# A change to a kernel

A Trainium2 kernel in Tile for eight cores. Each change is traced through the code before it is run; then its result is given, and at the end why.

## The inputs

From the reference program:

~~~python
kernel_name = 'mk_audio_tower_d1_tok_audfeat512_r4_853c15'
~~~

The reference program's inputs, by name, type and shape, before any split over the cores:

~~~text
x: bfloat16 [8, 64, 1000]
L0_tok_W1: bfloat16 [202, 808]
L0_tok_b1: bfloat16 [808]
L0_tok_W2: bfloat16 [808, 128]
L0_tok_b2: bfloat16 [128]
L0_attn_A: bfloat16 [32, 32]
L0_attn_B: bfloat16 [32, 128]
L0_attn_C: bfloat16 [128, 32]
L0_attn_D: bfloat16 [128]
L0_attn_log_dt: bfloat16 [128]
L0_attn_W_out: bfloat16 [128, 128]
L0_attn_b_out: bfloat16 [128]
L0_ffn_Wuz: bfloat16 [256, 128]
L0_ffn_buz: bfloat16 [256]
L0_ffn_Wwz: bfloat16 [256, 256]
L0_ffn_bwz: bfloat16 [256]
L0_ffn_Wur: bfloat16 [256, 128]
L0_ffn_bur: bfloat16 [256]
L0_ffn_Wwr: bfloat16 [256, 256]
L0_ffn_bwr: bfloat16 [256]
L0_ffn_Wu: bfloat16 [256, 128]
L0_ffn_bu: bfloat16 [256]
L0_ffn_Ww: bfloat16 [256, 256]
L0_ffn_bw: bfloat16 [256]
L0_ffn_Wo: bfloat16 [128, 256]
L0_ffn_bo: bfloat16 [128]
~~~

## The kernel

This version passes the check below. Parts that the changes do not touch are left out, as marked.

~~~python
import numpy as np
import ml_dtypes
import concourse.bass as bass
import concourse.tile as tile
from concourse import mybir
from concourse.masks import make_identity
DT = mybir.dt
AF = mybir.ActivationFunctionType
OP = mybir.AluOpType
ET = mybir.EngineType
F32, F16, BF = DT.float32, DT.float16, DT.bfloat16
L = 320
CHUNKS = [(0, 8), (8, 12), (12, 18), (18, 28), (28, 48), (48, 88), (88, 128), (128, 192), (192, 256), (256, 320)]
PARTS = [(0, 64), (64, 128), (128, 256), (256, 320)]
NDBL = 11
PI = float(np.pi)
def _mu(n, a=3e-6):
    out = []
    for _ in range(n):
        out.append(2 / (1 + a))
        r = (1 - a) / (1 + a)
        a = 1 - r * r
    return out
def input_shard_spec():
    return {"x": (("core_a", "core_b", "hbm"), None, None)}
# ... lines 26 to 28 left out
    ph = 2 * np.pi * ((n * k) % 200) / 200
# ... lines 30 to 40 left out
def kernel(tc, ins, outs):
    nc = tc.nc
    from contextlib import ExitStack
    with ExitStack() as es:
        sb = es.enter_context(tc.sbuf_pool(name="sb", bufs=1))
        def T(shape, dt, name):
            return sb.tile(shape, dt, name=name)
        mm = nc.tensor.matmul
        V, A_, G = nc.vector, nc.scalar, nc.gpsimd
# ... lines 50 to 60 left out
        w2 = T([101, 8, 128], BF, "w2")
# ... lines 62 to 68 left out
        boP = T([128, 128], BF, "boP")
        ab16, an16 = T([102, L], F16, "ab16"), T([101, L], F16, "an16")
        ones = T([128, 128], BF, "ones")
# ... lines 72 to 75 left out
        idt, id16, id32 = T([128, 128], BF, "idt"), T([128, 128], F16, "id16"), T([32, 32], F32, "id32")
# ... lines 77 to 113 left out
        U = pk.tile([128, 512], F32, name="U")
        X = pk.tile([128, 512], F32, name="X")
        pro = ExitStack()
        pp = pro.enter_context(tc.psum_pool(name="pp", bufs=1))
        pR, pP, pRE, pIM, pH0, pH1 = [pp.tile([128, 512], F32, name="q" + n) for n in ("R", "P", "RE", "IM", "H0", "H1")]
        PB, gates = {}, []
        def swap():
            pro.close()
            ps = es.enter_context(tc.psum_pool(name="ps", bufs=1))
            for k in "rcz":
                b = ps.tile([128, 2, 512], F32, name="g" + k)
                gates.append(b)
                PB[k] = (b[:, 0, :], b[:, 1, :])
        plan = []
        def op(eng, dur, fn, r, w, pr, rel=0.0):
            plan.append((eng, dur, fn, tuple(r.split()), tuple(w.split()), pr, rel))
        e, dts, mh = T([128, 128], F32, "e"), T([128, 1], F32, "dts"), T([128, 1], F32, "mh")
# ... lines 131 to 141 left out
        AX = mybir.AxisListType.X
        V.memset(AbT[:], 0.0)
        V.memset(BbT[:], 0.0)
        def vop(dur, fn, r, w, pr=0, rel=0.0):
            op("DVE", dur, fn, r, w, pr, rel)
        def pop(dur, fn, r, w, pr=0, rel=0.0):
            op("PE", dur, fn, r, w, pr, rel)
        def aop(dur, fn, r, w, pr=0, rel=0.0):
            op("ACT", dur, fn, r, w, pr, rel)
        def gop(dur, fn, r, w, pr=0, rel=0.0):
            op("POOL", dur, fn, r, w, pr, rel)
# ... lines 153 to 163 left out
        bx = X[:, 0:16].bitcast(F16)
        vop(0.085, lambda: V.tensor_scalar(I2[:], id32[:], 2.0, None, op0=OP.mult), "id32", "I2", 3)
        for k in range(1, NDBL + 1):
            gop(0.1, lambda k=k: G.tensor_scalar(cI[:, k, :], id32[:], float(1 - mu[k]), None, op0=OP.mult), "id32", f"cI{k}", 3, 10.6)
        vop(0.146, lambda: V.tensor_scalar(Mq[:], M[:], Dr[:, 0:1], None, op0=OP.mult), "M Dr", "Mq")
        vop(0.1, lambda: V.transpose(MqT[:], Mq[:]), "Mq", "MqT")
        pop(0.107, lambda: mm(qR, MqT[:], MqT[:], start=True, stop=True), "MqT", "qR")
        vop(0.1, lambda: V.scalar_tensor_tensor(Rm[0][:], qR, -mu[0] / 32, id32[:], op0=OP.mult, op1=OP.add), "qR id32", "R0")
        vop(0.1, lambda: V.tensor_tensor(Pm[0][:], Rm[0][:], id32[:], op=OP.add), "R0 id32", "P0")
        def upd(k):
            b = (k + 1) % 3
            pop(0.107, lambda: mm(qP, Rm[b][:], Pm[k % 2][:], start=True, stop=True), f"R{b} P{k % 2}", "qP")
            vop(0.102, lambda: V.tensor_tensor(Pm[1 - k % 2][:], qP, Pm[k % 2][:], op=OP.add), f"qP P{k % 2}", f"P{1 - k % 2}")
        def dbl(k):
            a, b = k % 3, (k + 1) % 3
            pop(0.107, lambda: mm(qR, Rm[a][:], Rm[a][:], start=True, stop=True), f"R{a}", "qR")
            if k > 0:
                upd(k - 1)
            vop(0.102, lambda: V.scalar_tensor_tensor(Rm[b][:], qR, mu[k + 1], cI[:, k + 1, :], op0=OP.mult, op1=OP.add), f"qR cI{k + 1}", f"R{b}")
        for k in range(NDBL):
            dbl(k)
        upd(NDBL - 1)
        P = Pm[NDBL % 2]
        pn = f"P{NDBL % 2}"
        pB = pR[:, 64:96]
        pop(0.107, lambda: mm(qR, Mq[:], P[:], start=True, stop=True), "Mq " + pn, "qR")
        pop(0.107, lambda: mm(qP, P[:], Mq[:], start=True, stop=True), "Mq " + pn, "qP")
        vop(0.098, lambda: V.tensor_scalar(Xm[:], qR, gain, None, op0=OP.mult), "qR", "Xm")
        vop(0.098, lambda: V.tensor_scalar(XT[:], qP, gain, None, op0=OP.mult), "qP", "XT")
        pop(0.107, lambda: mm(qR, MqT[:], Xm[:], start=True, stop=True), "MqT Xm", "qR")
        vop(0.102, lambda: V.tensor_tensor(Zm[:], I2[:], qR, op=OP.subtract), "I2 qR", "Zm")
        pop(0.107, lambda: mm(qP, Zm[:], XT[:], start=True, stop=True), "Zm XT", "qP")
        vop(0.098, lambda: V.tensor_copy(iT16[:, 0:32], qP), "qP", "iT")
        vop(0.158, lambda: V.scalar_tensor_tensor(AbT[:32, 0:32], qP, Dr2[:, 0:1], id32[:], op0=OP.mult, op1=OP.subtract), "qP Dr2 id32", "AbT")
        pop(0.107, lambda: mm(pR[:, 64:96], bs16[:], iT16[:, 0:32], start=True, stop=True), "bs iT", "qR", 3)
        vop(0.1, lambda: V.tensor_copy(BbT[:, 0:32], pR[:, 64:96]), "qR", "BbT", 3)
        xT = T([128, 2, 384], BF, "xT")
        xb = X[:, :].bitcast(BF)
        ub = U[:, :].bitcast(BF)
        g16 = T([101, 8, L], F16, "g16")
        h = T([128, 3, 128], F32, "h")
        hb2 = T([128, 3, 128], F32, "hb2")
        x1 = T([128, 3, 128], F16, "x1")
        x1T = T([128, 384], F16, "x1T")
        def layernorm(dst, src, nm, eng=None):
            n = src.shape[0]
            p0 = src.base_partition() if callable(src.base_partition) else src.base_partition
            st = T([128, 6], F32, "st" + nm)
            ag = T([128, 2], F32, "ag" + nm)
            rs = T([128, 1], F32, "rs" + nm)
            ve = T([128, 1], F32, "ve" + nm)
            sl = slice(p0, p0 + n)
            ops = [
                lambda: V.bn_stats(st[sl, :], src),
                lambda: V.bn_aggr(ag[sl, :], st[sl, :]),
                lambda: V.tensor_scalar(ve[sl, :], ag[sl, 1:2], 1e-5, None, op0=OP.add),
                lambda: G.tensor_tensor(rs[sl, :], ve[sl, :], nhalf[sl, :], op=OP.pow),
                lambda: (eng or V).tensor_scalar(dst, src, ag[sl, 0:1], rs[sl, 0:1], op0=OP.subtract, op1=OP.mult),
            ]
            return ops
        slices = ((0, 64), (64, L))
        f = {}
# ... lines 226 to 228 left out
        class Tok:
            def __init__(self, q):
                self.q = q
                self.a, self.b = slices[q]
                self.pr = (1, 2)[q]
                self.n = self.b - self.a
                self.RE, self.IM = ((pRE, pIM), (pH0, pH1))[q][0][:101, 0:self.n], ((pRE, pIM), (pH0, pH1))[q][1][:101, 0:self.n]
            def F(self, nm):
                return f[nm, self.q][:]
            def N(self, names):
                if self.q:
                    names = names.replace("pRE", "pH0").replace("pIM", "pH1")
                return " ".join(x if x in ("pRE", "pIM", "pH0", "pH1", "X", "tbl") else f"{x}.{self.q}" for x in names.split())
            def go(self, kind, dur, fn, r, w, rel=0.0, pr=None):
                op(kind, dur, fn, self.N(r), self.N(w), self.pr if pr is None else max(pr, 0), rel)
            def front(self):
                q, a, b, F, RE, IM, go = self.q, self.a, self.b, self.F, self.RE, self.IM, self.go
                n = self.n
                bk, bn, js = ((xb, "X", ((0, 0, 128),)), (ub, "U", ((0, 0, 128), (1, 128, 96), (2, 224, 96))))[q]
                def tr():
                    for j, o, g in js:
                        for kh in range(2):
                            nc.tensor.transpose(bk[:, kh * 320 + o:kh * 320 + o + g], x_sb[:g, j, kh * 128:kh * 128 + 128], idb[:g, :g])
                def dftmm(dst, i, c):
                    kh, j = c // 2, c % 2
                    mm(dst, dft[:, kh, j, i, :], xT[:, kh, a:b], start=(c == 0), stop=(c == 3))
# ... lines 255 to 263 left out
                go("DVE", 0.065 + self.n / 960, lambda: V.tensor_tensor(F("s"), F("re2"), F("im2"), op=OP.add), "re2 im2", "s")
                go("ACT", d, lambda: A_.activation(F("xa"), RE, AF.Abs), "pRE", "xa")
            def root(self):
                F, go = self.F, self.go
                d, dv = 0.095 + self.n / 1200, 0.065 + self.n / 960
                go("ACT", d, lambda: A_.activation(F("ls"), F("s"), AF.Ln, bias=tiny[:101, 0:1]), "s tbl", "ls")
                go("ACT", d - 0.045, lambda: A_.activation(F("r"), F("ls"), AF.Exp, scale=0.5), "ls tbl", "r")
                go("DVE", dv, lambda: V.tensor_tensor(F("den"), F("r"), F("xa"), op=OP.add), "r xa", "den")
                go("ACT", d - 0.045, lambda: A_.activation(F("ls"), F("den"), AF.Ln), "den tbl", "ls")
                go("ACT", d - 0.045, lambda: A_.activation(F("rec"), F("ls"), AF.Exp, scale=-1.0), "ls tbl", "rec")
            def mid(self):
                q, a, b, F, RE, IM, go = self.q, self.a, self.b, self.F, self.RE, self.IM, self.go
                d, dv, dp = 0.145 + self.n / 1200, 0.065 + self.n / 960, (0.23, 0.71)[q]
                go("ACT", d, lambda: A_.activation(F("sx"), RE, AF.Sign, bias=tiny[:101, 0:1]), "pRE", "sx", pr=1 + 2 * q)
                go("DVE", dv, lambda: V.tensor_tensor(F("iq"), IM, F("sx"), op=OP.mult), "pIM sx", "iq", pr=1 + 2 * q)
                go("DVE", dv, lambda: V.tensor_tensor(F("w"), F("iq"), F("rec"), op=OP.mult), "iq rec", "w")
                go("ACT", d, lambda: A_.activation(F("sy"), IM, AF.Sign, bias=tiny[:101, 0:1]), "pIM", "sy", pr=1 + 2 * q)
                go("POOL", dp, lambda: G.tensor_tensor(F("m"), F("sy"), F("sx"), op=OP.mult), "sx sy", "m", pr=1 + 2 * q)
                go("POOL", dp, lambda: G.tensor_tensor(F("q0"), F("sy"), F("m"), op=OP.subtract), "sy m", "q0", pr=1 + 2 * q)
                go("ACT", d - 0.05, lambda: A_.activation(ab16[0:101, a:b], F("r"), AF.Copy, scale=1.0 / 32), "r", "ab16", pr=1 + 2 * q)
            def arc(self):
                a, b, F, go = self.a, self.b, self.F, self.go
                d, dv = 0.095 + self.n / 1200, 0.065 + self.n / 960
                go("ACT", d, lambda: A_.activation(F("at"), F("w"), AF.Arctan), "w tbl", "at", pr=3 * self.q)
                go("DVE", dv, lambda: V.scalar_tensor_tensor(an16[:, a:b], F("q0"), PI / 4, F("at"), op0=OP.mult, op1=OP.add), "q0 at", "an16", pr=3 * self.q)
            def w1(self):
                a, b = self.a, self.b
                for m in range(8):
                    bi = m % 4
                    bn = ("pRE", "pIM", "U", "X")[bi]
                    pm = (pRE, pIM, U, X)[bi][:101, 0:b - a]
                    er = T([101, b - a], F32, f"er{m}")
                    op("PE", self.n * 2 / 1200, lambda m=m, pm=pm: w1mm(m, a, b, pm), "ab16.0 an16.0 w1b", bn, 1)
                    op("ACT", 0.05 + self.n / 1200, lambda pm=pm, er=er: w1erf(er[:], pm), bn + " tbl", f"er{m}", 1)
                    op("DVE", 0.065 + self.n / 960, lambda m=m, pm=pm, er=er: w1g(m, a, b, er[:], pm), f"er{m} {bn}", f"g{m}", 1)
        def w1mm(m, a, b, pm, parts=(0, 1)):
            if 0 in parts:
                mm(pm, w1a[:, m * 101:(m + 1) * 101], ab16[:, a:b], start=True, stop=False)
            if 1 in parts:
                mm(pm, w1b[:, m * 101:(m + 1) * 101], an16[:, a:b], start=False, stop=True)
        def w1erf(er, pm):
            A_.activation(er, pm, AF.Erf, scale=float(32 / np.sqrt(2)))
        def w1g(m, a, b, er, pm):
            V.scalar_tensor_tensor(g16[:, m, a:b], er, 1.0, pm, op0=OP.add, op1=OP.mult)
        class Part:
            def __init__(self, i):
                self.a, self.b = PARTS[i]
                self.j = self.a // 128
                self.o = self.j * 128
                self.p0, self.p1 = self.a - self.o, self.b - self.o
                self.sl = slice(self.p0, self.p1)
                self.ln = layernorm(x1[self.sl, self.j, :], h[self.sl, self.j, :], f"a{i}")
            def w2mm(self, ph, m):
                mm(ph[:self.p1, :], g16[:, m, self.o:self.b], w2[:, m, :], start=(m == 0), stop=(m == 7))
            def hop(self, ph):
                V.scalar_tensor_tensor(h[self.sl, self.j, :], ph[self.sl, :], 16.0, b2bc[self.sl, :], op0=OP.mult, op1=OP.add)
            def hbop(self):
                G.tensor_tensor(hb2[self.sl, self.j, :], h[self.sl, self.j, :], bobc[self.sl, :], op=OP.add)
            def tr(self, tb):
                mm(tb, x1[:self.p1, self.j, :], id16[:self.p1, self.sl], start=True, stop=True)
            def cp(self, tb):
                A_.activation(x1T[:, self.a:self.b], tb, AF.Copy)
            def uB(self):
                mm(U[:, self.a:self.b], BbT[:], x1T[:, self.a:self.b], start=False, stop=True, skip_group_check=True)
            def hb_mm(self, ps=X):
                mm(ps[:self.p1, 384:512], x1T[:, self.o:self.b], WDT[:], start=True, stop=True)
            def hb_add(self, ps=X):
                V.tensor_tensor(hb2[self.sl, self.j, :], ps[self.sl, 384:512], hb2[self.sl, self.j, :], op=OP.add)
        parts = [Part(i) for i in range(4)]
        def w2ln():
            p = parts[0]
            ph, tb = pRE[:, 384:512], U[:, 448:512]
            for m in range(8):
                op("PE", 0.107, lambda m=m: p.w2mm(ph, m), f"g{m} pRE", "pRE", 1, 17.0)
            op("DVE", 0.202, lambda: p.hop(ph), "pRE", "h0", 1)
            op("DVE", 0.202, p.ln[0], "h0", "st0", 1)
            op("POOL", 0.383, p.hbop, "h0", "hb0", 2)
            op("DVE", 0.075, p.ln[1], "st0", "ag0", 1)
            op("DVE", 0.069, p.ln[2], "ag0", "ve0", 1)
            op("POOL", 0.505, p.ln[3], "ve0", "rs0", 1)
            op("DVE", 0.256, p.ln[4], "rs0 ag0 h0", "x10", 1)
            op("PE", 0.107, lambda: p.tr(tb), "x10 id16", "U", 1)
            op("ACT", 0.105, lambda: p.cp(tb), "U", "xt0", 1)
        W = {k: T([128, 2, 256], BF, "W" + k) for k in "rzc"}
        UW = T([128, 3, 256], BF, "UW")
        WoT, wtT = T([128, 2, 128], BF, "WoT"), T([128, 128], BF, "wtT")
        WDT, WCT = T([128, 128], F16, "WDT"), T([128, 128], F16, "WCT")
        V.memset(WCT[:], 0.0)
        d32 = T([128, 1], F32, "d32")
        def wprep(k, rel):
            for ih in range(2):
                for oh in range(2):
                    op("PE", 0.107, lambda ih=ih, oh=oh: nc.tensor.transpose(xb[:, ih * 256 + oh * 128:ih * 256 + oh * 128 + 128], wn[k][:, oh, ih * 128:(ih + 1) * 128], idb), "", "X", 3, rel)
            for ih in range(2):
                op("ACT", 0.264, lambda ih=ih: A_.activation(W[k][:, ih, :], xb[:, ih * 256:(ih + 1) * 256], AF.Copy), "X", f"W{k}{ih}", 3)
        def uprep(rel):
            for i, k in enumerate("rzc"):
                for oh in range(2):
                    op("PE", 0.107, lambda i=i, k=k, oh=oh: nc.tensor.transpose(xb[:, i * 256 + oh * 128:i * 256 + oh * 128 + 128], un[k][:, oh, :], idb), "", "X", 3, rel)
            for i in range(3):
                op("ACT", 0.264, lambda i=i: A_.activation(UW[:, i, :], xb[:, i * 256:(i + 1) * 256], AF.Copy), "X", f"UW{i}", 3)
        def oprep(rel):
            for kh in range(2):
                op("PE", 0.107, lambda kh=kh: nc.tensor.transpose(xb[:, kh * 128:kh * 128 + 128], won[:, kh * 128:(kh + 1) * 128], idb), "", "X", 3, rel)
            op("PE", 0.107, lambda: nc.tensor.transpose(xb[:, 256:384], wout[:], idb), "", "X", 3, rel)
            op("ACT", 0.158, lambda: A_.activation(wtT[:], xb[:, 256:384], AF.Copy), "X", "wtT", 3)
            op("ACT", 0.264, lambda: A_.activation(WoT[:].rearrange("p a b -> p (a b)"), xb[:, 0:256], AF.Copy), "X", "WoT", 3)
            op("POOL", 0.124, lambda: G.tensor_copy(d32[:], d_bf[:]), "", "d32", 3, rel)
            op("PE", 0.107, lambda: mm(X[:32, 256:384], c_bf[:], wtT[:], start=True, stop=True), "wtT", "X", 3)
            op("POOL", 0.574, lambda: G.tensor_scalar(WDT[:], wtT[:], d32[:, 0:1], None, op0=OP.mult), "wtT d32", "WDT", 3)
            op("DVE", 0.198, lambda: V.tensor_copy(WCT[:32, :], X[:32, 256:384]), "X", "WCT", 3)
        t0, t1 = Tok(0), Tok(1)
# ... lines 376 to 402 left out
        def emit_plan():
# ... lines 404 to 406 left out
            for i, (eng, dur, fn, r, w, pr, rel) in enumerate(plan):
# ... lines 408 to 410 left out
                for x in w:
                    if x in lw:
                        deps[i].add((lw[x], 0))
                    for k in rd.get(x, ()):
                        if k != i:
                            deps[i].add((k, 0))
                for x in r:
                    rd.setdefault(x, []).append(i)
                for x in w:
                    lw[x] = i
                    rd[x] = []
            lat = {"PE": 0.197, "ACT": 0.165, "DVE": 0.145, "POOL": 0.2}
            end, free, order = {}, dict.fromkeys(lat, 0.0), []
            todo, last = list(range(n)), False
            while todo:
                cand = []
                for i in todo:
                    if all(d in end for d, _ in deps[i]):
                        eng, dur, fn, r, w, pr, rel = plan[i]
                        t = max([rel, free[eng]] + [end[d] + (0.0 if plan[d][0] == eng and (eng == "PE" or not raw) else lat[plan[d][0]] + (0.1 if pr else 0.0)) for d, raw in deps[i]])
                        cand.append((t, pr, i))
                t0, p0, i0 = min(cand)
                best = min((p, t, i) for t, p, i in cand if t <= t0 + 0.03 and plan[i][0] == plan[i0][0])
                p, t, i = best
                for t2, p2, i2 in cand:
                    if plan[i2][0] == plan[i][0] and p2 < p and p2 <= 1 and t2 < t + plan[i][1] - (0.1 if p2 == 0 else 0.2):
                        p, t, i = p2, t2, i2
                eng, dur = plan[i][0], plan[i][1]
                if eng == "PE":
                    small = plan[i][4][0] in ("qR", "qP")
                    dur += 0.109 * (small != last)
                    last = small
                end[i] = free[eng] = t + dur
                order.append((t, len(order), i))
                todo.remove(i)
            for t, _, i in sorted(order):
                plan[i][2]()
        S = T([128, 384], F16, "S")
        zero = lambda x, d, w="": gop(d, lambda: G.memset(x, 0.0), "", w, 5, 15.0)
        zero(S[:], 0.35, "S")
        hist = T([128, L + 1, 4], F32, "hist")
        V.memset(hist[:, 0, :], 0.0)
        hv = lambda t: hist[:, t, :].rearrange("p (m i) -> p m i", i=2)[:, :, 1]
        hs16 = T([128, 2, 384], F16, "hs16")
        zero(hs16[:], 0.67)
        WS = T([128, 2, 256], F16, "WS")
        two = lambda n, dt: [T([128, 2], dt, n + str(i)) for i in range(2)]
        z, rh = two("z", F32), two("rh", F16)
        four = lambda n: [T([128, 2, 2], F32, n + str(i)) for i in range(2)]
        om, cv = four("om"), four("cv")
        for t in om:
            zero(t[:], 0.03)
        flat = lambda x: x[:].rearrange("p m i -> p (m i)")
        c16 = two("c16", F16)
        vp = [T([128, 2, 2], F16, f"vp{i}") for i in range(2)]
        h1 = T([128, 3, 128], F32, "h1")
        x2 = [T([128, 128], F16, f"x2_{i}") for i in range(2)]
        for t in x2:
            zero(t[:], 0.135)
        x2T = [T([128, 64], F16, f"x2T_{i}") for i in range(2)]
        o32 = T([128, 128], F32, "o32")
        mine = [T([128, 256], BF, "mine0"), T([64, 128], BF, "mine1")]
        every = [T([128, 8, 256], BF, "every0"), T([64, 8, 128], BF, "every1")]
        out = outs[0]
        started = set()
        def wmm(bank, col, w, kh, m, rhs):
            mm(bank[m][:, col:col + 1], w[:, kh, m * 128:(m + 1) * 128], rhs, start=False, stop=True, skip_group_check=True)
        def ssm_mm(k):
            if 0 < k < L:
                mm(U[:, k:k + 1], AbT[:], S[:, k - 1:k], start=False, stop=True, skip_group_check=True)
        def ssm_act(k):
            if k < L:
                A_.activation(S[:, k:k + 1], U[:, k:k + 1], AF.Tanh)
        def bulk(ci, which):
            t0, t1 = CHUNKS[ci]
            for i, k in enumerate("rzc"):
                if k not in which:
                    continue
                for m in range(2):
                    bk = PB[k][m]
                    st = (k, m) not in started
                    started.add((k, m))
                    mm(bk[:, t0:t1], UW[:, i, m * 128:(m + 1) * 128], x2T[ci % 2][:, 0:t1 - t0], start=st, stop=False, skip_group_check=True)
                    mm(bk[:, t0:t1], biasL[:, i, m * 128:(m + 1) * 128], ones[:, 0:t1 - t0], start=False, stop=True, skip_group_check=True)
        class Chunk:
            def __init__(self, ci):
                self.ci = ci
                self.t0, self.t1 = CHUNKS[ci]
                self.j = self.t0 // 128
                self.o = self.j * 128
                p1 = self.p1 = self.t1 - self.o
                self.hh = h1[:p1, self.j, :]
                self.xx = x2[ci % 2]
                self.ln = layernorm(self.xx[:p1, :], self.hh, f"b{ci}")
                self.ps = X[:, 256:256 + self.t1 - self.t0]
            def a_mm(self):
                mm(X[:, 0:128], S[:, self.o:self.o + 128], WCT[:], start=True, stop=True)
            def a_add(self):
                V.tensor_tensor(self.hh, X[:self.p1, 0:128], hb2[:self.p1, self.j, :], op=OP.add)
            def tr(self):
                mm(self.ps, self.xx[:], id16[:, self.t0 - self.o:self.t1 - self.o], start=True, stop=True)
            def cp(self):
                A_.activation(x2T[self.ci % 2][:, 0:self.t1 - self.t0], self.ps, AF.Copy)
        def post0():
            c = Chunk(0)
# ... lines 516 to 521 left out
            vop(0.256, c.ln[4], "lnrs lnag h1", "lnx")
            pop(0.053, c.tr, "lnx", "X")
            aop(0.057, c.cp, "X", "x2T0")
            for i, (k, bn) in enumerate((("z", "pH0 pH1"), ("c", "pRE pIM"), ("r", "qR qP"))):
                pop(0.12, lambda i=i, k=k: (i == 0 and swap(), bulk(0, k)), "x2T0 UW0 UW1 UW2", bn)
        class Filler:
            STEP = 1169
            WIN = {
                "act1": ("ACT", -513, -190, 0),
                "dve0": ("DVE", -277, 10, 1),
                "pool": ("POOL", 576, 1440, 2),
                "pe0": ("PE", -172, 140, 3),
                "pe": ("PE", 328, 550, 5),
                "dve": ("DVE", 72, 278, 4),
            }
            LAT = {("PE", "ACT"): 200, ("PE", "DVE"): 200, ("ACT", "PE"): 226, ("ACT", "DVE"): 204, ("DVE", "PE"): 218, ("DVE", "DVE"): 135,
                   ("DVE", "POOL"): 230, ("POOL", "DVE"): 230, ("POOL", "PE"): 250, ("DVE", "ACT"): 220, ("POOL", "POOL"): 60, ("ACT", "POOL"): 230}
            def __init__(self):
                self.cur, self.items, self.locks = {}, {}, []
            def fit(self, slots, dur, est, after):
                for t in range(max(1, int(est // self.STEP) - 1), 2 * L):
                    for s in slots:
                        eng, w0, w1, o = self.WIN[s]
                        if (t, o) < after:
                            continue
                        st = max(t * self.STEP + w0, self.cur.get((t, s), 0), est)
                        if st + dur <= t * self.STEP + w1:
                            return st, t, s
                raise AssertionError
            def task(self, ops, est=0, after=(0, 0)):
                done, i, first = [], 0, est
                trial, lock = [], None
                e0, pe, pa = est, None, after
                while i < len(ops):
                    slots, dur, fn, lk = ops[i]
                    est = e0 if pe is None else e0 + self.LAT.get((pe, self.WIN[slots[0]][0]), 60)
                    if "a" in lk:
                        mark = (i, e0, pe, pa, est)
                        floor = est
                    if "a" in lk or lock is None:
                        base = est
                    st, t, s = self.fit(slots, dur, base if "a" in lk else est, pa)
                    if "a" in lk:
                        lock = st
                    trial.append((i, st, t, s, dur, fn))
                    self.cur_save = self.cur.get((t, s))
                    hist_cur = ((t, s), self.cur.get((t, s)))
                    self.cur[(t, s)] = st + dur
                    trial[-1] += (hist_cur,)
                    e0, pe, pa = st + dur, self.WIN[s][0], (t, self.WIN[s][3])
                    if "r" in lk:
                        bad = [b for a, b in self.locks if lock < b and a < e0]
                        if bad:
                            while trial and trial[-1][0] >= mark[0]:
                                (key, old) = trial.pop()[6]
                                if old is None:
                                    self.cur.pop(key)
                                else:
                                    self.cur[key] = old
                            i, e0, pe, pa, _ = mark
                            ops = list(ops)
                            e0 = max(bad) - (0 if pe is None else self.LAT.get((pe, self.WIN[ops[i][0][0]][0]), 60)) + 1
                            lock = None
                            continue
                        self.locks.append((lock, e0))
                        lock = None
                    i += 1
                out = []
                for (_, st, t, s, dur, fn, _) in trial:
                    self.items.setdefault((t, s), []).append((st, fn))
                    out.append((st + dur, self.WIN[s][0], (t, self.WIN[s][3])))
                return out
            def run(self, t, slot):
                for _, fn in sorted(self.items.pop((t, slot), []), key=lambda x: x[0]):
                    fn()
        fl = Filler()
        run = fl.run
        PEs, DVs = ("pe0", "pe"), ("dve0", "dve")
        ready = {0: None}
        def plan_part(w1cols, ps):
            a, b = w1cols
            big = b - a > 128
            end = (0, (0, 0))
            er = [T([101, b - a], F32, f"erl{a}{i}") for i in range(2)]
            pm = X[:101, 0:b - a]
            gend = []
            for m in range(8):
                mms = [(PEs, 160, lambda m=m: w1mm(m, a, b, pm, (0,)), "a"), (PEs, 160, lambda m=m: w1mm(m, a, b, pm, (1,)), "")] if big else [(PEs, 107, lambda m=m: w1mm(m, a, b, pm), "a")]
                o = fl.task(mms + [(("act1",), 50 + (b - a) * 5 // 6, lambda m=m: w1erf(er[m % 2][:], pm), ""), (("dve0",) if big else DVs, 66 + (b - a) * 17 // 16, lambda m=m: w1g(m, a, b, er[m % 2][:], pm), "r")])
                gend.append(o[-1])
            g_end, g_after = max(x[0] for x in gend), max(x[2] for x in gend)
            for i in ps:
                p = parts[i]
                ph, tb = X[:, 0:128], X[:, 256:256 + p.b - p.a]
                o = fl.task([(PEs, 214, lambda p=p, ph=ph, m=m: (p.w2mm(ph, m), p.w2mm(ph, m + 1)), "a" if m == 0 else "") for m in (0, 2, 4, 6)]
                            + [(DVs, 202, lambda p=p, ph=ph: p.hop(ph), "r")], g_end + 218, g_after)
                e, _, af = o[-1]
                fl.task([(("pool",), 383, p.hbop, "")], e + 230, af)
                o = fl.task([(DVs, 202, p.ln[0], ""), (DVs, 75, p.ln[1], ""), (DVs, 69, p.ln[2], ""), (("pool",), 505, p.ln[3], ""), (("dve0",), 256, p.ln[4], ""),
                             (PEs, 107, lambda p=p, tb=tb: p.tr(tb), "a"), (("act1",), 50 + (p.b - p.a) * 5 // 6, lambda p=p, tb=tb: p.cp(tb), "r"), (PEs, 107, p.uB, "")], e + 135, af)
                print("uB", p.a, "needed", (p.a - 8) // 2, "placed", o[-1][2])
                x = fl.task([(PEs, 107, p.hb_mm, "a"), (DVs, 202, p.hb_add, "r")], o[-2][0] + 226, o[-2][2])
                ready[i] = x[-1]
        def plan_chunk(ci):
            c = Chunk(ci)
            n = c.t1 - c.t0
            st = (c.t1 - nssm + 1) // 2
            est, af = st * fl.STEP + 200, (st, 2)
            part = max(i for i, (a, b) in enumerate(PARTS) if a < c.t1)
            add_est, add_af = (ready[part][0] + 135, ready[part][2]) if ready[part] else (0, (0, 0))
            o = fl.task([(("pe",), 107, c.a_mm, "a"), (DVs, 202, c.a_add, "r")], max(est, add_est), max(af, add_af))
            e, _, af = o[-1]
            o = fl.task([(DVs, 202, c.ln[0], ""), (DVs, 75, c.ln[1], ""), (DVs, 69, c.ln[2], ""), (("pool",), 505, c.ln[3], ""), (DVs, 200, c.ln[4], ""),
                         (PEs, 53, c.tr, "a"), (("act1",), 50 + n * 5 // 6, c.cp, "r")], e + 135, af)
            e, _, af = o[-1]
            d = 4 * max(27, n * 5 // 6)
            bs = [fl.task([(sl, d, lambda k=k: bulk(ci, k), "")], e + 226, af)[0][2] for k, sl in (("r", ("pe",)), ("c", ("pe0",)), ("z", ("pe",)))]
            print("chunk", c.t0, "deadline", c.t0 - 1, "placed", max(bs))
        def plan_out(t0, t1):
            j = t0 // 128
            sl = slice(t0 - j * 128, t1 - j * 128)
            def cv():
                A_.activation(hs16[:, :, t0:t1], hist[:, t0 + 1:t1 + 1, :].rearrange("p t (m i) -> p m t i", i=2)[:, :, :, 1], AF.Copy)
            def om_a():
                for kh in range(2):
                    mm(X[:, 128:256], hs16[:, kh, j * 128:(j + 1) * 128], WoT[:, kh, :], start=(kh == 0), stop=False)
            def om_b():
                mm(X[:, 128:256], ones[:], boP[:], start=False, stop=True)
            def sg():
                A_.activation(o32[sl, :], X[sl, 128:256], AF.Sigmoid)
            def ad():
                G.tensor_tensor(mn(t0, t1), o32[sl, :], h1[sl, j, :], op=OP.add)
            fl.task([(("act1",), 200, cv, ""), (("pe",), 214, om_a, "a"), (PEs, 107, om_b, ""), (("act1",), 158, sg, "r"), (("pool",), 410, ad, "")],
                    (t1 + 1) * fl.STEP - 513, (t1 + 1, 0))
        def mn(t0, t1):
            j = t0 // 128
            sl = slice(t0 - j * 128, t1 - j * 128)
            return mine[1][sl, :] if j == 2 else mine[0][sl, j * 128:(j + 1) * 128]
        def hs_copy(t0, t1):
            A_.activation(hs16[:, :, t0:t1], hist[:, t0 + 1:t1 + 1, :].rearrange("p t (m i) -> p m t i", i=2)[:, :, :, 1], AF.Copy)
        def gather(g):
            k, p0, p1 = ((0, 0, 128), (1, 0, 32), (1, 32, 64))[g]
            ev = every[k][p0:p1, :, :]
            cc.remote_dma_broadcast_einops(ev, mine[k][p0:p1, :], remote_sem=cc.sems[g], repeat="R p f -> S p R f")
            cc.wait_inc(cc.sems[g], 16, acquire=[ev])
            for j in ((0, 1), (2,), (2,))[g]:
                nc.sync.dma_start(out=out[:, j * 128 + p0:j * 128 + p1, :].rearrange("r p d -> p r d"), in_=ev[:, :, (j % 2) * 128:(j % 2) * 128 + 128])
        coll = ExitStack()
        nssm = CHUNKS[0][1]
        for k in range(nssm):
            if k:
                pop(0.027, lambda k=k: ssm_mm(k), "S AbT U", "U")
            aop(0.052, lambda k=k: ssm_act(k), "U tbl", "S")
        post0()
        with tc.manual_schedule(engines={ET.PE, ET.Activation, ET.DVE, ET.Pool}):
            emit_plan()
            RR, CC, ZZ = gates
# ... lines 679 to 685 left out
            plan_part((128, 320), (2, 3))
            for ci in range(6, len(CHUNKS)):
                plan_chunk(ci)
            for t0 in range(0, 256, 64):
                plan_out(t0, t0 + 64)
            plan_out(256, 288)
            for t in range(L):
                a, b = t % 2, 1 - t % 2
                RP = slice(408 + 2 * a, 410 + 2 * a)
                if t > 0:
                    for kh in range(2):
                        for m in range(2):
                            wmm(PB["r"], t, WS, kh, m, c16[b][:, kh:kh + 1])
                    ssm_act(cur)
                    cur += 1
                    run(t, "act1")
                    if t == L - 1:
                        mm(X[:, 128:256], ones[:], boP[:], start=True, stop=False)
                    for kh in range(2):
                        V.tensor_tensor(vp[b][:, kh, 1:2], om[b][:, kh, 1:2], c16[b][:, kh:kh + 1], op=OP.mult)
                    V.tensor_tensor_scan(hist[:, t, :], flat(om[b]), flat(cv[b]), 0.0, op0=OP.mult, op1=OP.add)
                    if t == L - 1:
                        hs_copy(288, t)
                    for kh, m in ((0, 1), (1, 0), (1, 1)):
                        wmm(PB["z"], t, W["z"], kh, m, vp[b][:, kh, 0:1])
                    ssm_mm(cur)
                    for kh in range(2):
                        for m in range(2):
                            wmm(PB["z"], t, W["z"], kh, m, vp[b][:, kh, 1:2])
                    A_.activation(RR[:, 0, RP], RR[:, :, t], AF.Sigmoid)
                    ssm_act(cur)
                    cur += 1
                    run(t, "dve0")
                    V.tensor_tensor(rh[a][:], RR[:, 0, RP], hv(t), op=OP.mult)
                A_.activation(om[a][:, 0, 1:2], ZZ[:, 0, t:t + 1], AF.Sigmoid, scale=-1.0)
                A_.activation(z[a][:], ZZ[:, :, t], AF.Sigmoid)
                A_.activation(om[a][:, 1, 1:2], ZZ[:, 1, t:t + 1], AF.Sigmoid, scale=-1.0)
                G.tensor_tensor(vp[a][:, :, 0], z[a][:], hv(t), op=OP.mult)
                G.tensor_tensor(cv[a][:, :, 1], z[a][:], hv(t), op=OP.mult)
                run(t, "pool")
                if t == 240:
                    cc = coll.enter_context(tc.collective(replica_groups=[list(range(8))], shared_outs=[x[:] for x in every], sems=3))
                if t in (262, 294):
                    gather(t // 280)
                run(t, "pe0")
                ssm_mm(cur)
                if t > 0:
                    for m in range(2):
                        for kh in range(2):
                            wmm(PB["c"], t, W["c"], kh, m, rh[a][:, kh:kh + 1])
                if t < L - 1:
                    A_.activation(WS[:, 0, 192:256], W["r"][:, 0, 192:256], AF.Copy, scale=om[a][:, 0, 1:2])
                for m in range(2):
                    A_.activation(c16[a][:, m:m + 1], PB["c"][m][:, t:t + 1], AF.Tanh)
                A_.activation(cv[a][:, :, 0], CC[:, :, t], AF.Tanh)
                run(t, "dve")
                run(t, "pe")
                if t < L - 1:
                    V.tensor_scalar(WS[:, 0, 0:192], W["r"][:, 0, 0:192], om[a][:, 0, 1:2], None, op0=OP.mult)
                    V.tensor_scalar(WS[:, 1, :], W["r"][:, 1, :], om[a][:, 1, 1:2], None, op0=OP.mult)
                    for kh in range(2):
                        for m in range(2):
                            wmm(PB["r"], t + 1, W["r"], kh, m, vp[a][:, kh, 0:1])
                    wmm(PB["z"], t + 1, W["z"], 0, 0, vp[a][:, 0, 0:1])
            a = (L - 1) % 2
            V.tensor_tensor_scan(hist[:, L, :], flat(om[a]), flat(cv[a]), 0.0, op0=OP.mult, op1=OP.add)
            hs_copy(L - 1, L)
            for kh in range(2):
                mm(X[:, 128:256], hs16[:, kh, 256:384], WoT[:, kh, :], start=False, stop=(kh == 1))
            A_.activation(o32[32:64, :], X[32:64, 128:256], AF.Sigmoid)
            V.tensor_tensor(mn(288, 320), o32[32:64, :], h1[32:64, 2, :], op=OP.add)
        gather(2)
        coll.close()
~~~

## The check

Each version is built for the chip and then run in the instruction-level simulator with its race detector on. The run must end, and the outputs must be finite and agree with the reference within bounds. A version can fail by a data race, a semaphore race, a deadlock, NaN or inf, wrong values, a read of memory that it has not written, or a refusal by the build. The simulator fills memory that was never written with NaN and refuses most reads of bytes that still belong to an earlier tile. Tile gives a tile its slot at its first write; tiles of one tag take their slots in the order in which the code first writes them, while other ready work may be reordered; a deadlock over slots is found when the kernel is built.

## Change 1, to the kernel above

~~~diff
--- before.py
+++ after.py
@@ -200,11 +200,14 @@
         xT = T([128, 2, 384], BF, "xT")
         xb = X[:, :].bitcast(BF)
         ub = U[:, :].bitcast(BF)
-        g16 = T([101, 8, L], F16, "g16")
+        g16 = T([101, 8, 384], F16, "g16")
+        G.memset(g16[:, :, L:384], 0.0)
         h = T([128, 3, 128], F32, "h")
         hb2 = T([128, 3, 128], F32, "hb2")
         x1 = T([128, 3, 128], F16, "x1")
         x1T = T([128, 384], F16, "x1T")
+        G.memset(x1T[:, L:384], 0.0)
+        G.memset(x1[64:128, 2, :], 0.0)
         def layernorm(dst, src, nm, eng=None):
             n = src.shape[0]
             p0 = src.base_partition() if callable(src.base_partition) else src.base_partition
@@ -312,21 +315,22 @@
                 self.o = self.j * 128
                 self.p0, self.p1 = self.a - self.o, self.b - self.o
                 self.sl = slice(self.p0, self.p1)
+                self.pf = 128 if i else 64
                 self.ln = layernorm(x1[self.sl, self.j, :], h[self.sl, self.j, :], f"a{i}")
             def w2mm(self, ph, m):
-                mm(ph[:self.p1, :], g16[:, m, self.o:self.b], w2[:, m, :], start=(m == 0), stop=(m == 7))
+                mm(ph[:self.pf, :], g16[:, m, self.o:self.o + self.pf], w2[:, m, :], start=(m == 0), stop=(m == 7))
             def hop(self, ph):
                 V.scalar_tensor_tensor(h[self.sl, self.j, :], ph[self.sl, :], 16.0, b2bc[self.sl, :], op0=OP.mult, op1=OP.add)
             def hbop(self):
                 G.tensor_tensor(hb2[self.sl, self.j, :], h[self.sl, self.j, :], bobc[self.sl, :], op=OP.add)
             def tr(self, tb):
-                mm(tb, x1[:self.p1, self.j, :], id16[:self.p1, self.sl], start=True, stop=True)
+                mm(tb, x1[:self.pf, self.j, :], id16[:self.pf, self.sl], start=True, stop=True)
             def cp(self, tb):
                 A_.activation(x1T[:, self.a:self.b], tb, AF.Copy)
             def uB(self):
                 mm(U[:, self.a:self.b], BbT[:], x1T[:, self.a:self.b], start=False, stop=True, skip_group_check=True)
             def hb_mm(self, ps=X):
-                mm(ps[:self.p1, 384:512], x1T[:, self.o:self.b], WDT[:], start=True, stop=True)
+                mm(ps[:self.pf, 384:512], x1T[:, self.o:self.o + self.pf], WDT[:], start=True, stop=True)
             def hb_add(self, ps=X):
                 V.tensor_tensor(hb2[self.sl, self.j, :], ps[self.sl, 384:512], hb2[self.sl, self.j, :], op=OP.add)
         parts = [Part(i) for i in range(4)]
@@ -451,8 +455,10 @@
         hist = T([128, L + 1, 4], F32, "hist")
         V.memset(hist[:, 0, :], 0.0)
         hv = lambda t: hist[:, t, :].rearrange("p (m i) -> p m i", i=2)[:, :, 1]
-        hs16 = T([128, 2, 384], F16, "hs16")
-        zero(hs16[:], 0.67)
+        hs16 = T([128, 2, 256], F16, "hs16")
+        hsL = T([128, 128, 4], F16, "hsL")
+        zero(hsL[:], 0.45)
+        zero(hs16[:], 0.45)
         WS = T([128, 2, 256], F16, "WS")
         two = lambda n, dt: [T([128, 2], dt, n + str(i)) for i in range(2)]
         z, rh = two("z", F32), two("rh", F16)
@@ -532,8 +538,9 @@
                 "pool": ("POOL", 576, 1440, 2),
                 "pe0": ("PE", -172, 140, 3),
                 "pe": ("PE", 328, 550, 5),
-                "dve": ("DVE", 72, 278, 4),
+                "dve": ("DVE", 72, 205, 4),
             }
+            TIGHT = dict(WIN, dve=("DVE", 72, 278, 4))
             LAT = {("PE", "ACT"): 200, ("PE", "DVE"): 200, ("ACT", "PE"): 226, ("ACT", "DVE"): 204, ("DVE", "PE"): 218, ("DVE", "DVE"): 135,
                    ("DVE", "POOL"): 230, ("POOL", "DVE"): 230, ("POOL", "PE"): 250, ("DVE", "ACT"): 220, ("POOL", "POOL"): 60, ("ACT", "POOL"): 230}
             def __init__(self):
@@ -541,7 +548,7 @@
             def fit(self, slots, dur, est, after):
                 for t in range(max(1, int(est // self.STEP) - 1), 2 * L):
                     for s in slots:
-                        eng, w0, w1, o = self.WIN[s]
+                        eng, w0, w1, o = (self.TIGHT if self.tight else self.WIN)[s]
                         if (t, o) < after:
                             continue
                         st = max(t * self.STEP + w0, self.cur.get((t, s), 0), est)
@@ -599,6 +606,7 @@
         PEs, DVs = ("pe0", "pe"), ("dve0", "dve")
         ready = {0: None}
         def plan_part(w1cols, ps):
+            fl.tight = w1cols[0] == 64
             a, b = w1cols
             big = b - a > 128
             end = (0, (0, 0))
@@ -618,11 +626,12 @@
                 e, _, af = o[-1]
                 fl.task([(("pool",), 383, p.hbop, "")], e + 230, af)
                 o = fl.task([(DVs, 202, p.ln[0], ""), (DVs, 75, p.ln[1], ""), (DVs, 69, p.ln[2], ""), (("pool",), 505, p.ln[3], ""), (("dve0",), 256, p.ln[4], ""),
-                             (PEs, 107, lambda p=p, tb=tb: p.tr(tb), "a"), (("act1",), 50 + (p.b - p.a) * 5 // 6, lambda p=p, tb=tb: p.cp(tb), "r"), (PEs, 107, p.uB, "")], e + 135, af)
+                             (PEs, 107, lambda p=p, tb=tb: p.tr(tb), "a"), (("act1",), 50 + (p.b - p.a) * 5 // 6, lambda p=p, tb=tb: p.cp(tb), "r"), (("pe",), 107, p.uB, "")], e + 135, af)
                 print("uB", p.a, "needed", (p.a - 8) // 2, "placed", o[-1][2])
                 x = fl.task([(PEs, 107, p.hb_mm, "a"), (DVs, 202, p.hb_add, "r")], o[-2][0] + 226, o[-2][2])
                 ready[i] = x[-1]
         def plan_chunk(ci):
+            fl.tight = ci < 5
             c = Chunk(ci)
             n = c.t1 - c.t0
             st = (c.t1 - nssm + 1) // 2
@@ -640,25 +649,28 @@
         def plan_out(t0, t1):
             j = t0 // 128
             sl = slice(t0 - j * 128, t1 - j * 128)
-            def cv():
-                A_.activation(hs16[:, :, t0:t1], hist[:, t0 + 1:t1 + 1, :].rearrange("p t (m i) -> p m t i", i=2)[:, :, :, 1], AF.Copy)
             def om_a():
                 for kh in range(2):
-                    mm(X[:, 128:256], hs16[:, kh, j * 128:(j + 1) * 128], WoT[:, kh, :], start=(kh == 0), stop=False)
+                    mm(X[:, 128:256], hs_tile(kh, j), WoT[:, kh, :], start=(kh == 0), stop=False)
             def om_b():
                 mm(X[:, 128:256], ones[:], boP[:], start=False, stop=True)
             def sg():
                 A_.activation(o32[sl, :], X[sl, 128:256], AF.Sigmoid)
             def ad():
                 G.tensor_tensor(mn(t0, t1), o32[sl, :], h1[sl, j, :], op=OP.add)
-            fl.task([(("act1",), 200, cv, ""), (("pe",), 214, om_a, "a"), (PEs, 107, om_b, ""), (("act1",), 158, sg, "r"), (("pool",), 410, ad, "")],
+            fl.task([(("act1",), 200, lambda: hs_copy(t0, t1), ""), (("pe",), 214, om_a, "a"), (PEs, 107, om_b, ""), (("act1",), 158, sg, "r"), (("pool",), 410, ad, "")],
                     (t1 + 1) * fl.STEP - 513, (t1 + 1, 0))
         def mn(t0, t1):
             j = t0 // 128
             sl = slice(t0 - j * 128, t1 - j * 128)
             return mine[1][sl, :] if j == 2 else mine[0][sl, j * 128:(j + 1) * 128]
+        def hs_tile(kh, j):
+            return hsL[:, :, 2 * kh + 1] if j == 2 else hs16[:, kh, j * 128:(j + 1) * 128]
+        def odd(x):
+            return x.rearrange("p t (m i) -> p m t i", i=2)[:, :, :, 1]
         def hs_copy(t0, t1):
-            A_.activation(hs16[:, :, t0:t1], hist[:, t0 + 1:t1 + 1, :].rearrange("p t (m i) -> p m t i", i=2)[:, :, :, 1], AF.Copy)
+            dst = odd(hsL[:, t0 - 256:t1 - 256, :]) if t0 >= 256 else hs16[:, :, t0:t1]
+            A_.activation(dst, odd(hist[:, t0 + 1:t1 + 1, :]), AF.Copy)
         def gather(g):
             k, p0, p1 = ((0, 0, 128), (1, 0, 32), (1, 32, 64))[g]
             ev = every[k][p0:p1, :, :]
@@ -699,13 +711,9 @@
                     ssm_act(cur)
                     cur += 1
                     run(t, "act1")
-                    if t == L - 1:
-                        mm(X[:, 128:256], ones[:], boP[:], start=True, stop=False)
                     for kh in range(2):
                         V.tensor_tensor(vp[b][:, kh, 1:2], om[b][:, kh, 1:2], c16[b][:, kh:kh + 1], op=OP.mult)
                     V.tensor_tensor_scan(hist[:, t, :], flat(om[b]), flat(cv[b]), 0.0, op0=OP.mult, op1=OP.add)
-                    if t == L - 1:
-                        hs_copy(288, t)
                     for kh, m in ((0, 1), (1, 0), (1, 1)):
                         wmm(PB["z"], t, W["z"], kh, m, vp[b][:, kh, 0:1])
                     ssm_mm(cur)
@@ -720,6 +728,8 @@
                 A_.activation(om[a][:, 0, 1:2], ZZ[:, 0, t:t + 1], AF.Sigmoid, scale=-1.0)
                 A_.activation(z[a][:], ZZ[:, :, t], AF.Sigmoid)
                 A_.activation(om[a][:, 1, 1:2], ZZ[:, 1, t:t + 1], AF.Sigmoid, scale=-1.0)
+                if t == L - 1:
+                    hs_copy(288, t)
                 G.tensor_tensor(vp[a][:, :, 0], z[a][:], hv(t), op=OP.mult)
                 G.tensor_tensor(cv[a][:, :, 1], z[a][:], hv(t), op=OP.mult)
                 run(t, "pool")
@@ -735,11 +745,13 @@
                             wmm(PB["c"], t, W["c"], kh, m, rh[a][:, kh:kh + 1])
                 if t < L - 1:
                     A_.activation(WS[:, 0, 192:256], W["r"][:, 0, 192:256], AF.Copy, scale=om[a][:, 0, 1:2])
-                for m in range(2):
+                for m in range(2 if t < L - 1 else 0):
                     A_.activation(c16[a][:, m:m + 1], PB["c"][m][:, t:t + 1], AF.Tanh)
                 A_.activation(cv[a][:, :, 0], CC[:, :, t], AF.Tanh)
                 run(t, "dve")
                 run(t, "pe")
+                if t == L - 2:
+                    mm(X[:, 128:256], ones[:], boP[:], start=True, stop=False)
                 if t < L - 1:
                     V.tensor_scalar(WS[:, 0, 0:192], W["r"][:, 0, 0:192], om[a][:, 0, 1:2], None, op0=OP.mult)
                     V.tensor_scalar(WS[:, 1, :], W["r"][:, 1, :], om[a][:, 1, 1:2], None, op0=OP.mult)
@@ -748,10 +760,9 @@
                             wmm(PB["r"], t + 1, W["r"], kh, m, vp[a][:, kh, 0:1])
                     wmm(PB["z"], t + 1, W["z"], 0, 0, vp[a][:, 0, 0:1])
             a = (L - 1) % 2
-            V.tensor_tensor_scan(hist[:, L, :], flat(om[a]), flat(cv[a]), 0.0, op0=OP.mult, op1=OP.add)
-            hs_copy(L - 1, L)
+            V.tensor_tensor_scan(hsL[:, 63, :], flat(om[a]), flat(cv[a]), 0.0, op0=OP.mult, op1=OP.add)
             for kh in range(2):
-                mm(X[:, 128:256], hs16[:, kh, 256:384], WoT[:, kh, :], start=False, stop=(kh == 1))
+                mm(X[:, 128:256], hs_tile(kh, 2), WoT[:, kh, :], start=False, stop=(kh == 1))
             A_.activation(o32[32:64, :], X[32:64, 128:256], AF.Sigmoid)
             V.tensor_tensor(mn(288, 320), o32[32:64, :], h1[32:64, 2, :], op=OP.add)
         gather(2)
~~~

### Trace

1. The hunks in order.
   - `g16` widens to 384 columns, with `G.memset` on columns 320:384. `x1T[:, 320:384]` and `x1[64:128, 2, :]` are also zeroed.
   - `Part` gains `pf`, used in `w2mm`, `tr` and `hb_mm`.
   - `hs16` shrinks to 256 columns. New `hsL` is [128, 128, 4] F16. Both are zeroed in the plan.
   - `Filler.WIN["dve"]` narrows to 72..205. `TIGHT` keeps 278, chosen by `fl.tight`, which `plan_part` and `plan_chunk` set.
   - `uB` is limited to slot `pe`.
   - `plan_out`, `hs_tile`, `odd` and `hs_copy` route times from 256 upward into `hsL`.
   - In the loop, the `boP` matmul moves to the end of t=318 and `hs_copy(288, t)` moves behind three sigmoids. The last `c16` tanh is dropped, and the last scan writes `hsL[:, 63, :]`.

2. `pf`. Part 0 has p1=64, pf=64. Parts 1 and 2 have p1=128, pf=128. Only part 3 changes: o=256, p1=64, pf=128. It reads `g16[:, m, 256:384]`. Columns 256:320 come from `w1g(m, 128, 320)` and 320:384 from the memset, whose `:` covers all 101 partitions and 8 values of m. `tr` reads `x1[:128, 2, :]`: rows 0:64 come from `ln[4]`, 64:128 from the memset. Its `id16[:128, 0:64]` gives 64 output columns, matching `tb` = `X[:, 256:320]`. `hb_mm` reads `x1T[:, 256:384]`, filled by `cp` (256:320) and the memset. Every byte has a writer issued before the plan or before its reader, and the zero rows add nothing.

3. Does a 128-row start matmul for part 3 clear bits that another group in `X` still needs? On the Trainium skill's PSUM page a first matmul clears the 2 KiB bank over the quadrants written, so quadrants 2 and 3 are now included. Filler work on `X` runs between "a" and "r" marks, and `self.locks` rejects overlap: `w2mm`..`hop`, `tr`..`cp`, `hb_mm`..`hb_add`, `om_a`..`sg` are all marked. No group is open across another, so the wider clearing is harmless.

4. `TIGHT = dict(WIN, ...)` is evaluated in the class body where `WIN` is already bound. `__init__` does not set `tight`, so could `fit` run first? The printed callers of `fl.task` are `plan_part`, `plan_chunk` and `plan_out`. The first two set it at their top, and `plan_out` is printed after them, inheriting False. Lines 679 to 685 are left out, so the calls there are not seen.

5. Does any item no longer fit? The `dve` slot is now 133 wide. Items of 202 or 200 use `DVs`, which includes `dve0` at 287. The big `w1g` is 66+204=270 in `dve0`. `ln[1]` at 75 and `ln[2]` at 69 fit either slot. `AssertionError` is not provoked by width.

6. Can the narrower window push work past its deadline? Chunk 5 (48, 88) is the closest, being the first with tight False. st=(88-8+1)//2=40.
   - `a_mm` is in `pe` at 40, ending 435. `a_add` is in `dve0` of 41, -277..-75.
   - `ln[0]` would have fitted `dve` at 72..274. Now it goes to `dve0` of 42. `ln[1]` is in `dve` of 42 at 72..147, `ln[2]` in `dve0` of 43, `ln[3]` in `pool` of 43 (576..1081).
   - `ln[4]` is in `dve0` of 45, `tr` in `pe` of 45 at 328..381, `cp` in `act1` of 46.
   - Each bulk takes 4*33=132: `r` in `pe` of 46, `c` in `pe0` of 46. `z` would end at 592 > 550, so it goes to `pe` of 47.

   The first use of column 48 is `wmm(PB["r"], 48, ...)` and `wmm(PB["z"], 48, ...)` at the end of t=47, after `run(47, "pe")`. This uncontended placement meets the deadline with nothing to spare.

7. Later chunks: chunk 6 has st=60 against 87, chunk 7 has 92 against 127, chunk 8 124 against 191, chunk 9 156 against 255. One or two more steps do no damage. For `uB` at 128 the need is step 60. Eight `w1` tasks of about three steps each, then about nine for part 2, come to some 33 steps. Contention with the left-out calls cannot be added up here; 60 leaves room. Part (64, 128) keeps the wide window, though its `uB` has one slot fewer.

8. `hsL` indices. `hs_copy(256, 288)` writes `hsL[:, 0:32, :]` odd from `hist[257:289]`. `hs_copy(288, 319)` writes 32:63 from `hist[289:320]`, whose last row 319 the scan of t=319 wrote before the copy. The final scan writes row 63 = 319-256. `hist[:, 320, :]` is now unwritten, and no printed line reads it. Both sides of `odd` have shape [128, 2, n].

9. `hs_tile(kh, 2)` = `hsL[:, :, 2*kh+1]` is [128, 128] with step 4 elements along the partition: a legal stationary operand with partitions in dim 0. Rows 64:128 of the time axis are zeroed by `zero(hsL[:], 0.45)`, emitted in the plan before the loop. For j=0 and 1, `hs16[:, kh, 0:256]` is fully zeroed too.

10. Final scan output in F16: `om[..0]` is zero, so each pair gives cv0, then om1*cv0+cv1 at positions 1 and 3. These are the odd elements `hs_tile` takes. The skill gives VectorE fp32 internal compute, so only the stored result is rounded, as the former copy rounded it. Whether the builder checks a scan's output type is not shown.

11. The `boP` matmul with start at t=318 opens the group in `X[:, 128:256]`. Is there a later start in `X` before the closing matmuls? `plan_out(256, 288)` starts at step 289 and ends a few steps later; chunks end well before. Nothing printed touches `X` in t=319, so the bias bits survive and the two `WoT` matmuls add.

12. Dropped `c16[a]` at t=319: its readers are the r matmuls and `vp` of the next step, which does not exist. The final scan needs `om[a]` and `cv[a]`, both still written. Cross-engine orders for the moved copy and scan are drawn by tile dependencies on `hist` and `hsL`.

13. Weighing: all new operands have writers and the accumulation group is intact. The riskiest new access is the strided `hsL` read, closed by the planned zeroing, the two copies and the scan into row 63. Remaining doubt is a missed deadline (wrong values) under the narrowed `dve` slot with unseen planning calls, and the F16 scan. The forecast is a pass.

Verdict before the run: it passes the check (chance of passing: 81 in 100).

### Result

The version passed the check.

## Why change 1 passed

A near version read memory that it had not written, or went out of bounds:

~~~text
concourse.bass_interp.WorkerFailure: Worker process crashed during simulation: 1 (exit code 1), 2 (exit code 1), 3 (exit code 1), 4 (exit code 1), 5 (exit code 1), 6 (exit code 1), 7 (exit code 1), 8 (exit code 1)
Worker 1 raised RuntimeError: Attempt to read data for sbuf tensor hs16_296 (id: 135) accessed memory that's partially uninitialized
(The other workers' errors are in this exception's `raised`, and on stderr.)
~~~

From that version to this one:

~~~diff
--- before.py
+++ after.py
@@ -459,4 +459,5 @@
         hsL = T([128, 128, 4], F16, "hsL")
         zero(hsL[:], 0.45)
+        zero(hs16[:], 0.45)
         WS = T([128, 2, 256], F16, "WS")
         two = lambda n, dt: [T([128, 2], dt, n + str(i)) for i in range(2)]
~~~

The easiest place to break was the stationary operand of the output product. `om_a` takes all 128 time columns of a tile, while `plan_out` copies only 64 of them, or 32 in the last call, before each use. For the first call, `hs_copy(0, 64)` writes `hs16[:, :, 0:64]`, and `om_a` then reads `hs16[:, kh, 0:128]`. Columns 64:128 are at that moment filled only by `zero(hs16[:], 0.45)`.

The near version lacks exactly that line. Its message names `hs16_296` as "partially uninitialized", which fits this read; it does not name the instruction, but `om_a` is the only printed reader of `hs16`, and its first call already meets uncopied columns. The rule, from the check's text and the message, is that a plain matmul's read of never-written bytes is refused, even where the rows of the product that they feed are not used: `sg` reads only `X[sl, 128:256]`.

The new tile is covered the same way. `zero(hsL[:], 0.45)` fills times 64:128 of `hsL`, which no copy ever writes, and the part still uncopied when `om_a` runs for (256, 288). The wider part 3 reads are covered by the three `G.memset` lines.

On a chip. No chip run of this version is shown, and a pass in the simulator leaves that open.

The trace in hindsight. The forecast was right. Steps 8 and 9 decided it: they matched every `hsL` row with a writer and said `hs16` is "fully zeroed too", the line the near version lacked. Step 9 did not say why `hs16` needs it, namely the half-copied tile.

Step 6 holds on recount: `z` at `pe` of 47 equals the printed deadline, `c.t0 - 1` = 47, and column 48 is first used at the end of t=47, after `run(47, "pe")`. The next `pe` slot would be too late, so there is indeed nothing to spare, and the placement stands only if other tasks leave those slots free.

Steps 4, 6 and 7 rested on left-out calls. The pass settles the late-placement doubt and the F16 scan output's acceptance.

To carry over. When a tile is shrunk or split and its readers take whole 128-column blocks that are filled in pieces, check that each resulting tile is still cleared in full before the first block read, including columns whose products are discarded.
